# A change to a kernel

A Trainium2 kernel in Tile for eight cores. Each change is traced through the code before it is run; then its result is given, and at the end why.

## The reference

~~~python
import numpy as np
import jax
import jax.numpy as jnp
def _softmax(x, axis=-1):
    return jax.nn.softmax(x, axis=axis)
def _gelu(x):
    return jax.nn.gelu(x, approximate=True)
def _silu(x):
    return jax.nn.silu(x)
def _sigmoid(x):
    return jax.nn.sigmoid(x)
def _layernorm(x, axis=-1, eps=1e-05):
    m = jnp.mean(x, axis=axis, keepdims=True)
    v = jnp.var(x, axis=axis, keepdims=True)
    return (x - m) / jnp.sqrt(v + eps)
def _scatter_add(tgt, idx, src, axis=0):
    return tgt.at[idx].add(src)
def _segment_sum(src, seg, n):
    return jax.ops.segment_sum(src, seg, n)
kernel_name = 'mk_flamingo_gated_d1_seqx_r4_a6f72b'
def setup_float32(seed: int=0):
    np.random.seed(seed)
    _w = jnp.asarray
    def _rec_inputs():
        import jax
        import jax.numpy as jnp
        _rk = jax.random.key(0)
        x = -7.109e-05 + 0.9999 * jax.random.normal(jax.random.fold_in(_rk, 1), (4, 512, 512), jnp.float32)
        _lenS = 512 - jax.random.randint(jax.random.fold_in(_rk, 7), (4,), 0, max(1, 512 // 4) + 1, jnp.int32)
        _lenS2 = 512 - jax.random.randint(jax.random.fold_in(_rk, 8), (4,), 0, max(1, 512 // 4) + 1, jnp.int32)
        _ctx_512P = jax.random.normal(jax.random.fold_in(_rk, 11), (4, 16, 128), jnp.float32)
        _ctx_512c = jax.random.dirichlet(jax.random.fold_in(_rk, 511), 0.3 * jnp.ones((16,), jnp.float32), (4, 512))
        _ctx_512t = jnp.einsum('bsk,bkd->bsd', _ctx_512c, _ctx_512P)
        _ctx_512t = _ctx_512t * jax.lax.rsqrt(jnp.mean(jnp.square(_ctx_512t)) + 1e-12) * 0.953939
        ctx_512 = 2.81802e-05 + 1.00001 * (_ctx_512t + 0.3 * jax.random.normal(jax.random.fold_in(_rk, 611), (4, 512, 128), jnp.float32))
        _g = jax.random.normal(jax.random.fold_in(_rk, 9001), (2, 1), jnp.float32)
        _g = jnp.sign(_g) * jnp.maximum(jnp.abs(_g), 1.0) + (_g == 0) * 1.0
        g_xattn = _g[0]
        g_ffn = _g[1]
        return (x, ctx_512, g_xattn, g_ffn)
    x, ctx_512, g_xattn, g_ffn = _rec_inputs()
    def _L0_xattn_setup():
        import jax, jax.numpy as jnp
        import numpy as np
        EPS = 1e-06
        IMAGE_DIMS = 512
        key = jax.random.key(0)
        k1, k2, k3 = jax.random.split(key, 3)
        B, I, J, D = (16, 512, 512, 128)
        p = jax.random.normal(k1, (B, I, J), dtype=jnp.float32)
        k_v = jax.random.normal(k2, (B, J, D), dtype=jnp.float32)
        W_k = jax.random.normal(k3, (D, D), dtype=jnp.float32) * (1.0 / np.sqrt(D))
        b_k = jnp.zeros((D,), dtype=jnp.float32)
        ln_gamma = jnp.ones((J,), dtype=jnp.float32)
        ln_beta = jnp.zeros((J,), dtype=jnp.float32)
        return {'p': p, 'k_v': k_v, 'W_k': W_k, 'b_k': b_k, 'ln_gamma': ln_gamma, 'ln_beta': ln_beta}
    _L0_xattn_all = _L0_xattn_setup()
    _L0_xattn_in = {k: v for k, v in _L0_xattn_all.items() if k in ('W_k', 'b_k', 'ln_gamma', 'ln_beta')}
    del _L0_xattn_all
    def _L0_ffn_setup():
        import jax, jax.numpy as jnp
        import numpy as np
        B, S, H = (2, 256, 512)
        E, K, F = (8, 2, 352)
        N_SHARED = 2
        FS = F * N_SHARED
        ROUTED_SCALE = 1.0
        def _swiglu_mlp(x, wg, wu, wd):
            return jax.nn.silu(x @ wg.T) * (x @ wu.T) @ wd.T
        key = jax.random.key(0)
        ks = jax.random.split(key, 8)
        def w(k, shape, fan_in):
            return jax.random.normal(k, shape, jnp.float32) * (1.0 / np.sqrt(fan_in))
        return {'hidden_states': jax.random.normal(ks[0], (B, S, H), jnp.float32), 'gate_weight': w(ks[1], (E, H), H), 'w_gate': w(ks[2], (E, F, H), H), 'w_up': w(ks[3], (E, F, H), H), 'w_down': w(ks[4], (E, H, F), F), 'sw_gate': w(ks[5], (FS, H), H), 'sw_up': w(ks[6], (FS, H), H), 'sw_down': w(ks[7], (H, FS), FS)}
    _L0_ffn_all = _L0_ffn_setup()
    _L0_ffn_in = {k: v for k, v in _L0_ffn_all.items() if k in ('gate_weight', 'w_gate', 'w_up', 'w_down', 'sw_gate', 'sw_up', 'sw_down')}
    del _L0_ffn_all
    return {'x': x, 'ctx_512': ctx_512, 'g_xattn': g_xattn, 'g_ffn': g_ffn, 'L0_xattn_W_k': _L0_xattn_in['W_k'], 'L0_xattn_b_k': _L0_xattn_in['b_k'], 'L0_xattn_ln_gamma': _L0_xattn_in['ln_gamma'], 'L0_xattn_ln_beta': _L0_xattn_in['ln_beta'], 'L0_ffn_gate_weight': _L0_ffn_in['gate_weight'], 'L0_ffn_w_gate': _L0_ffn_in['w_gate'], 'L0_ffn_w_up': _L0_ffn_in['w_up'], 'L0_ffn_w_down': _L0_ffn_in['w_down'], 'L0_ffn_sw_gate': _L0_ffn_in['sw_gate'], 'L0_ffn_sw_up': _L0_ffn_in['sw_up'], 'L0_ffn_sw_down': _L0_ffn_in['sw_down']}
def reference_float32(x, ctx_512, g_xattn, g_ffn, L0_xattn_W_k, L0_xattn_b_k, L0_xattn_ln_gamma, L0_xattn_ln_beta, L0_ffn_gate_weight, L0_ffn_w_gate, L0_ffn_w_up, L0_ffn_w_down, L0_ffn_sw_gate, L0_ffn_sw_up, L0_ffn_sw_down):
    import jax
    import jax.numpy as jnp
    def _L0_xattn_ref(p, k_v, W_k, b_k, ln_gamma, ln_beta):
        import jax, jax.numpy as jnp
        import numpy as np
        EPS = 1e-06
        IMAGE_DIMS = 512
        kv = k_v @ W_k.T + b_k
        out = jnp.einsum('bij,bjd->bid', p, kv)
        scale = IMAGE_DIMS ** (-0.5)
        sim = jnp.einsum('bid,bjd->bij', out, kv) * scale
        mu = jnp.mean(sim, axis=-1, keepdims=True)
        var = jnp.var(sim, axis=-1, keepdims=True)
        sim = (sim - mu) * jax.lax.rsqrt(var + EPS) * ln_gamma + ln_beta
        attn = jax.nn.softmax(sim, axis=-1)
        return attn
    def _L0_ffn_ref(hidden_states, gate_weight, w_gate, w_up, w_down, sw_gate, sw_up, sw_down):
        import jax, jax.numpy as jnp
        import numpy as np
        B, S, H = (2, 256, 512)
        E, K, F = (8, 2, 352)
        N_SHARED = 2
        FS = F * N_SHARED
        ROUTED_SCALE = 1.0
        def _swiglu_mlp(x, wg, wu, wd):
            return jax.nn.silu(x @ wg.T) * (x @ wu.T) @ wd.T
        b, s, h = hidden_states.shape
        x = hidden_states.reshape(-1, h)
        T = x.shape[0]
        logits = x.astype(jnp.float32) @ gate_weight.astype(jnp.float32).T
        scores = jax.nn.softmax(logits, axis=-1)
        topk_w, topk_idx = jax.lax.top_k(scores, K)
        topk_w = topk_w / (jnp.sum(topk_w, axis=-1, keepdims=True) + 1e-20)
        topk_w = topk_w * ROUTED_SCALE
        cw = jnp.zeros((T, E), jnp.float32).at[jnp.arange(T)[:, None], topk_idx].add(topk_w)
        g = jax.nn.silu(jnp.einsum('th,efh->tef', x, w_gate)) * jnp.einsum('th,efh->tef', x, w_up)
        expert_out = jnp.einsum('tef,ehf->teh', g, w_down)
        y = jnp.einsum('te,teh->th', cw, expert_out).reshape(b, s, h)
        y = y + _swiglu_mlp(x, sw_gate, sw_up, sw_down).reshape(b, s, h)
        return y
    x = x + jnp.tanh(g_xattn[0]) * _L0_xattn_ref(_layernorm(x, axis=-1), ctx_512, L0_xattn_W_k, L0_xattn_b_k, L0_xattn_ln_gamma, L0_xattn_ln_beta)
    x = x + jnp.tanh(g_ffn[0]) * _L0_ffn_ref(_layernorm(x, axis=-1), L0_ffn_gate_weight, L0_ffn_w_gate, L0_ffn_w_up, L0_ffn_w_down, L0_ffn_sw_gate, L0_ffn_sw_up, L0_ffn_sw_down)
    return x
_drawn_inputs = setup_float32
def setup_float32(seed=0):
    import zlib
    import numpy as np
    out = dict(_drawn_inputs(seed))
    spreads = {'L0_xattn_b_k': (0.0, 2.0),
     'L0_xattn_ln_gamma': (1.0, 0.6),
     'L0_xattn_ln_beta': (0.0, 2.0)}
    factors = {'ctx_512': 3.975, 'L0_xattn_W_k': 8.0}
    for name, (base, spread) in spreads.items():
        noise = np.random.default_rng([zlib.crc32(name.encode()), seed]).standard_normal(out[name].shape)
        drawn = base * np.exp(spread * noise) if base else spread * noise
        out[name] = jnp.asarray(drawn.astype(out[name].dtype))
    for name, factor in factors.items():
        out[name] = (out[name] * factor).astype(out[name].dtype)
    return out
def setup_inputs():
    return {k: jnp.asarray(v).astype(jnp.bfloat16) for k, v in setup_float32(0).items()}
def reference(**inputs):
    out = reference_float32(**{k: v.astype(jnp.float32) for k, v in inputs.items()})
    return jax.tree.map(lambda v: v.astype(jnp.bfloat16), out)
~~~

## The kernel

This version passes the check below.

~~~python
from concourse import bass, mybir
from concourse.libnrt import (
    PhysicalAddress,
    get_dma_mask_from_physical,
    logical_to_physical_core_id,
)
F32 = mybir.dt.float32
BF = mybir.dt.bfloat16
I32 = mybir.dt.int32
ALU = mybir.AluOpType
ACTF = mybir.ActivationFunctionType
AX = mybir.AxisListType
C8 = ("core_a", "core_b", "hbm")
E, CAP = 8, 128
ROUND = 128
FT = (128, 128, 96)
S512 = 512 ** -0.5
def input_shard_spec():
    return {
        "x": (("core_a", "core_b"), "hbm", None),
        "ctx_512": (("core_a", "core_b"), None, None),
        "L0_ffn_w_gate": (C8, None, None),
        "L0_ffn_w_up": (C8, None, None),
        "L0_ffn_w_down": (C8, None, None),
        "L0_ffn_sw_gate": ("hbm", ("core_a", "core_b")),
        "L0_ffn_sw_up": ("hbm", ("core_a", "core_b")),
        "L0_ffn_sw_down": (("core_a", "core_b"), "hbm"),
    }
def flat(ap):
    n = len(ap.shape) - 1
    names = " ".join("abcd"[:n])
    return ap.rearrange(f"p {names} -> p ({names})") if n > 1 else ap
def flat8(ap):
    n = len(ap.shape) - 2
    names = " ".join("abcd"[:n])
    return ap.rearrange(f"p r {names} -> p r ({names})") if n > 1 else ap
def kernel(tc, ins, outs):
    with tc.sbuf_pool(name="sb", bufs=1) as sb, tc.psum_pool(name="pm", bufs=1) as pmm, tc.manual_schedule():
        body(tc, ins, outs[0], sb, pmm)
def body(tc, ins, out, sb, pmm):
    nc = tc.nc
    V, S, G, PE, SP = nc.vector, nc.scalar, nc.gpsimd, nc.tensor, nc.sync
    def tile(shape, dt, name):
        return sb.tile(shape, dt, name=name)
    mm = [pmm.tile([128, 512], F32, name=f"mm{i}") for i in range(5)]
    tw = pmm.tile([128, 512], F32, name="tw")
    acc = [pmm.tile([128, 512], F32, name=f"acc{i}") for i in range(2)]
    turn = [0]
    def bank():
        turn[0] += 1
        return mm[turn[0] % 5]
    def bf(t):
        return t[:].bitcast(BF)
    x_sb = tile([128, 2, 512], BF, "x_sb")
    ctx_sb = tile([128, 4, 128], BF, "ctx_sb")
    w_sb = tile([128, 128], BF, "w_sb")
    gb = tile([1, 2, 512], BF, "gb")
    gx = tile([128, 2], BF, "gx")
    gw_sb = tile([8, 512], BF, "gw_sb")
    sg_sb = tile([88, 4, 128], BF, "sg_sb")
    su_sb = tile([88, 4, 128], BF, "su_sb")
    sd_sb = tile([128, 352], BF, "sd_sb")
    wg_sb = tile([128, 3, 512], BF, "wg_sb")
    wu_sb = tile([128, 3, 512], BF, "wu_sb")
    wd_sb = tile([128, 4, 352], BF, "wd_sb")
    SP.dma_start(out=ctx_sb[:], in_=ins["ctx_512"][0].rearrange("(p m) c -> p m c", m=4))
    SP.dma_start(out=x_sb[:], in_=ins["x"][0].rearrange("(i p) h -> p i h", p=128))
    SP.dma_start(out=sg_sb[:], in_=ins["L0_ffn_sw_gate"].rearrange("(p m) h -> p m h", m=4))
    SP.dma_start(out=su_sb[:], in_=ins["L0_ffn_sw_up"].rearrange("(p m) h -> p m h", m=4))
    SP.dma_start(out=gb[:, 0, :], in_=ins["L0_xattn_ln_gamma"][:].unsqueeze(0))
    SP.dma_start(out=gb[:, 1, :], in_=ins["L0_xattn_ln_beta"][:].unsqueeze(0))
    SP.dma_start(out=sd_sb[:], in_=ins["L0_ffn_sw_down"][:, :])
    for m in range(3):
        for dst, nm in ((wg_sb, "L0_ffn_w_gate"), (wu_sb, "L0_ffn_w_up")):
            SP.dma_start(out=dst[0:FT[m], m, :], in_=ins[nm][0, 128 * m:128 * m + FT[m], :])
    SP.dma_start(out=wd_sb[:], in_=ins["L0_ffn_w_down"][0].rearrange("(c p) f -> p c f", p=128))
    ident = tile([128, 128], BF, "ident")
    onesm = tile([128, 128], BF, "onesm")
    ones1 = tile([128, 128], BF, "ones1")
    neg1 = tile([1, 128], BF, "neg1")
    nhalf = tile([128, 1], F32, "nhalf")
    phalf = tile([128, 1], F32, "phalf")
    warm = tile([128, 1], F32, "warm")
    nonem = tile([128, 1], BF, "nonem")
    utri = tile([128, 128], BF, "utri")
    iota = tile([128, 512], F32, "iota")
    iotab = tile([128, CAP], BF, "iotab")
    iotah = tile([128, 512], mybir.dt.float16, "iotah")
    gT = tile([128, 3, E * CAP], BF, "gT")
    yT = tile([128, 4, 512 + CAP], BF, "yT")
    xs = tile([128, 4, E * CAP], BF, "xs")
    mS = tile([128, 2, 352], BF, "mS")
    mSD = tile([128, 384], BF, "mSD")
    sb_su = tile([128, 3, 256], BF, "su")
    mG = [tile([128, 4, 2, fm], BF, f"mG{m}") for m, fm in enumerate(FT)]
    mD = [tile([128, 384], BF, f"mD{h}") for h in range(4)]
    aS = tile([128, 8, 2, 352], BF, "aS")
    aSD = tile([128, 8, 3, 128], BF, "aSD")
    aGt = [tile([128, 64 * fm + 128 - fm], BF, f"aG{m}") for m, fm in enumerate(FT)]
    aG = [t[:, 0:64 * fm].rearrange("p (r f) -> p r f", r=8) for t, fm in zip(aGt, FT)]
    aD = [tile([128, 8, 3, 128], BF, f"aD{h}") for h in range(4)]
    o_sb = tile([128, 4, 256], BF, "o_sb")
    o_all = tile([128, 4, 8, 256], BF, "o_all")
    V.memset(ident[:], 0.0)
    V.memset(nhalf[:], -0.5)
    V.memset(phalf[:], 0.5)
    V.memset(onesm[:], 1.0 / 512)
    V.memset(nonem[:], -1.0 / 512)
    V.memset(ones1[:], 1.0)
    V.memset(neg1[:], -1.0)
    V.memset(acc[0][96:128, 128:192], 0.0)
    V.memset(aGt[2][:, 64 * 96:], 0.0)
    for n in (3, 4, 1):
        V.memset(mm[n][:], 0.0)
    S.activation(warm[:], nhalf[:], ACTF.Exp)
    for n in (2, 0):
        S.activation(mm[n][:], nhalf[:, 0:1].to_broadcast([128, 512]), ACTF.Copy, scale=0.0)
    G.affine_select(out=ident[:], in_=ident[:], compare_op=ALU.not_equal, fill=1.0, base=0,
                    pattern=[[-1, 128]], channel_multiplier=1)
    G.dma_start(out=w_sb[:], in_=ins["L0_xattn_W_k"][:, :])
    G.dma_start(out=gx[:, 0:1], in_=ins["g_xattn"][:].unsqueeze(0).to_broadcast([128, 1]))
    G.dma_start(out=gx[:, 1:2], in_=ins["g_ffn"][:].unsqueeze(0).to_broadcast([128, 1]))
    G.dma_start(out=gw_sb[:], in_=ins["L0_ffn_gate_weight"][:, :])
    pieces = [(flat(mS[:]), flat8(aS[:]))] + [(flat(mG[m][:]), aG[m]) for m in range(3)] + \
        [(mD[h][:], flat8(aD[h][:])) for h in range(2)] + [(mSD[:], flat8(aSD[:]))] + \
        [(mD[h][:], flat8(aD[h][:])) for h in range(2, 4)]
    with tc.collective(replica_groups=[list(range(8))], shared_outs=[a for _, a in pieces] + [o_all[:]],
                       sems=len(pieces) + 6) as cc:
        def gather(n):
            m_, a_ = pieces[n]
            inc = cc.remote_dma_broadcast_einops(a_, m_, remote_sem=cc.sems[n], repeat="R p f -> S p R f")
            cc.wait_inc(cc.sems[n], inc, acquire=[a_])
        for _ in range(17):
            PE.matmul(acc[1][:, 0:128], onesm[:], ones1[:], start=True, stop=True)
        xT = tile([128, 4, 256], BF, "xT")
        p_x = [bf(bank()), bf(bank())]
        xv = x_sb[:].rearrange("p i (q m) -> p i m q", m=4)
        def x_T(u):
            for m in range(2):
                for i in range(2):
                    PE.transpose(p_x[u][:, m * 256 + i * 128:m * 256 + i * 128 + 128], xv[:, i, 2 * u + m, :], ident[:])
            S.copy(xT[:, 2 * u:2 * u + 2, :].rearrange("p a b -> p (a b)"), p_x[u][:, 0:512])
        p_mean = bank()
        for m in range(4):
            PE.matmul(p_mean[:, 128:129], ctx_sb[:, m, :], nonem[:], start=(m == 0), stop=(m == 3))
        for m in range(4):
            PE.matmul(p_mean[:, 0:128], onesm[:], ctx_sb[:, m, :], start=(m == 0), stop=(m == 3))
        cmean = tile([128, 129], F32, "cmean")
        V.tensor_copy(cmean[:], p_mean[:, 0:129])
        p_c = bf(bank())
        for m in range(4):
            PE.transpose(p_c[:, m * 128:(m + 1) * 128], ctx_sb[:, m, :], ident[:])
        ctxcT = tile([128, 512], BF, "ctxcT")
        S.activation(ctxcT[:].rearrange("c (p m) -> c m p", m=4), p_c[:, 0:512].rearrange("c (m p) -> c m p", m=4),
                     ACTF.Identity, bias=cmean[:, 128:129])
        ctxc = tile([128, 4, 128], BF, "ctxc")
        V.tensor_tensor(ctxc[:], ctx_sb[:], cmean[:, 0:128].unsqueeze(1).to_broadcast([128, 4, 128]), ALU.subtract)
        x_T(0)
        p_a = bank()
        PE.matmul(p_a[:, 0:128], w_sb[:], w_sb[:], start=True, stop=True)
        a_sb = tile([128, 128], BF, "a_sb")
        V.tensor_copy(a_sb[:], p_a[:, 0:128])
        st = [tile([128, 6], F32, f"st{i}") for i in range(2)]
        mv = [tile([128, 2], F32, f"mv{i}") for i in range(2)]
        epsb = [tile([128, 1], F32, f"epsb{i}") for i in range(2)]
        m2 = [tile([128, 1], F32, f"m2{i}") for i in range(2)]
        nb = [tile([128, 1], F32, f"nb{i}") for i in range(2)]
        V.bn_stats(st[0][:], x_sb[:, 0, :])
        x_T(1)
        p_u, p_ac = mm[0], acc[0]
        PE.matmul(p_ac[:], a_sb[:], ctxcT[:], start=True, stop=True)
        acT = tile([128, 512], BF, "acT")
        V.tensor_copy(acT[:], p_ac[:])
        ngam, nbet = tile([128, 512], BF, "ngam"), mm[2]
        PE.matmul(mm[1][:], neg1[:], gb[:, 0, :], start=True, stop=True)
        S.copy(ngam[:], mm[1][:])
        for m in range(4):
            PE.matmul(p_u[:, 0:256], ctxc[:, m, :], xT[:, m, :], start=(m == 0), stop=(m == 3))
        uT = tile([128, 256], BF, "uT")
        V.tensor_copy(uT[:], p_u[:, 0:256])
        p = bf(tw)
        for q, t in enumerate((sg_sb, su_sb)):
            for m in range(4):
                o = q * 352 + m * 88
                PE.transpose(p[:, o:o + 88], t[:, m, :], ident[0:88, 0:88])
        S.copy(mS[:].rearrange("c q (p m) -> c q m p", m=4), p[:, 0:704].rearrange("c (q m p) -> c q m p", q=2, m=4))
        gather(0)
        PE.matmul(nbet[:], neg1[:], gb[:, 1, :], start=True, stop=True)
        acTg = tile([128, 512], BF, "acTg")
        V.tensor_tensor(acTg[:], p_ac[:], ngam[:], ALU.mult)
        tg = tile([128, 2], F32, "tg")
        S.activation(tg[:], gx[:], ACTF.Tanh)
        tgx, tgf = tg[:, 0:1], tg[:, 1:2]
        def stats(i):
            V.bn_aggr(mv[i][:], st[i][:])
            V.tensor_scalar(epsb[i][:], mv[i][:, 1:2], 1e-5, 512e-6, ALU.add, ALU.mult)
        stats(0)
        V.bn_stats(st[1][:], x_sb[:, 1, :])
        stats(1)
        def gate_up_T(m, t):
            fm = FT[m]
            p = bf(t)
            for k in range(4):
                for q, w in enumerate((wg_sb, wu_sb)):
                    o = (k * 2 + q) * fm
                    PE.transpose(p[:, o:o + fm], w[0:fm, m, k * 128:(k + 1) * 128], ident[0:fm, 0:fm])
            return flat(mG[m][:]), p[:, 0:8 * fm]
        def down_T(src, dst, t, o):
            p = bf(t)
            for m, fm in enumerate(FT):
                PE.transpose(p[0:fm, o + m * 128:o + (m + 1) * 128], src[:, 128 * m:128 * m + fm], ident[:])
            return dst[:], p[:, o:o + 384]
        p_s = [mm[3], mm[4]]
        p_g = [mm[1], mm[0]]
        p_w = mm[3]
        turn[0] = 0
        def spin(n, t=p_w):
            for _ in range(n):
                PE.matmul(t[:], a_sb[:], acT[:], start=True, stop=True)
        for t, w in ((p_s, acT), (p_g, acTg)):
            for i in range(2):
                PE.matmul(t[i][:], uT[:, i * 128:(i + 1) * 128], w[:], start=True, stop=True)
        dG = [gate_up_T(m, (acc[1], tw, acc[0])[m]) for m in range(3)]
        zt = [tile([128, 512], F32, f"zt{i}") for i in range(2)]
        ssq = [tile([128, 1], F32, f"ssq{i}") for i in range(2)]
        sd = [tile([128, 1], F32, f"sd{i}") for i in range(2)]
        r = [tile([128, 1], F32, f"r{i}") for i in range(2)]
        for i in range(2):
            S.activation(xs[:, i, 0:512], p_s[i][:], ACTF.Square, scale=S512, accum_out=ssq[i][:])
        for i in range(2):
            G.tensor_tensor(ssq[i][:], ssq[i][:], epsb[i][:], ALU.add)
            G.tensor_tensor(sd[i][:], ssq[i][:], phalf[:], ALU.pow)
            S.activation(zt[i][:], nbet[:], ACTF.Identity, scale=sd[i][:])
        V.tensor_copy(dG[0][0][:, 0:512], dG[0][1][:, 0:512])
        V.reciprocal(r[0][:], sd[0][:])
        V.tensor_copy(dG[0][0][:, 512:1024], dG[0][1][:, 512:1024])
        gather(1)
        G.affine_select(out=utri[:], in_=ones1[:], compare_op=ALU.is_gt, fill=0.0, base=0,
                        pattern=[[1, 128]], channel_multiplier=-1)
        G.iota(iota[:], pattern=[[1, 512]], base=0, channel_multiplier=0, allow_small_or_imprecise_dtypes=True)
        G.tensor_scalar_add(iotab[:], iota[:, 0:CAP], 1.0)
        G.tensor_copy(iotah[:], iota[:])
        ex = [tile([128, 512], F32, f"ex{i}") for i in range(2)]
        x2 = tile([128, 2, 512], F32, "x2")
        xhi = tile([128, 2, 512], BF, "xhi")
        xlo = tile([128, 2, 512], BF, "xlo")
        xhT = tile([128, 4, 256], BF, "xhT")
        xlT = tile([128, 4, 256], BF, "xlT")
        nmx = [tile([128, 1], F32, f"mx{i}") for i in range(2)]
        sm = [tile([128, 1], F32, f"sm{i}") for i in range(2)]
        rs = [tile([128, 1], F32, f"rs{i}") for i in range(2)]
        var = [tile([128, 1], F32, f"var{i}") for i in range(2)]
        r2 = [tile([128, 1], F32, f"r2{i}") for i in range(2)]
        nm = [tile([128, 1], F32, f"nm{i}") for i in range(2)]
        def top(i):
            V.tensor_tensor_reduce(zt[i][:], p_g[i][:], zt[i][:], r[i][:], 3.0e38, ALU.add, ALU.min, nmx[i][:])
            S.activation(ex[i][:], zt[i][:], ACTF.Exp, scale=-1.0, bias=nmx[i][:], accum_out=sm[i][:])
        def ratio(i):
            V.reciprocal(rs[i][:], sm[i][:])
            V.tensor_mul(rs[i][:], rs[i][:], tgx)
        def residual(i):
            V.scalar_tensor_tensor(x2[:, i, :], ex[i][:], rs[i][:], x_sb[:, i, :], ALU.mult, ALU.add)
        def square(i):
            S.activation(xs[:, 2 + i, 0:512], x2[:, i, :], ACTF.Square, scale=S512, bias=nb[i][:], accum_out=var[i][:])
        def rstd(i):
            G.tensor_scalar(r2[i][:], var[i][:], 1e-5, None, ALU.add)
            G.tensor_tensor(r2[i][:], r2[i][:], nhalf[:], ALU.pow)
        def norm(i):
            V.tensor_scalar(xhi[:, i, :], x2[:, i, :], m2[i][:], r2[i][:], ALU.subtract, ALU.mult)
        def norm32(i):
            S.activation(ex[i][:], x2[:, i, :], ACTF.Identity, scale=r2[i][:], bias=nm[i][:])
        def shift(i):
            V.scalar_tensor_tensor(nm[i][:], m2[i][:], -1.0, r2[i][:], ALU.mult, ALU.mult)
        p_h = [bf(bank()), bf(bank())]
        def xhi_T(i):
            for k in range(4):
                PE.transpose(p_h[i][:, k * 128:(k + 1) * 128], xhi[:, i, k * 128:(k + 1) * 128], ident[:])
        def xh_evac(i):
            V.tensor_copy(xhT[:, :, i * 128:(i + 1) * 128],
                          p_h[i][:, 0:512].rearrange("p (k t) -> p k t", k=4))
        def part(d, a, b):
            S.copy(d[0][:, a:b], d[1][:, a:b])
        dD = [down_T(wd_sb[:, h, :], mD[h], acc[1], 384 * h) for h in range(2)]
        spin(4)
        top(0)
        V.reciprocal(r[1][:], sd[1][:])
        top(1)
        for i in range(2):
            V.scalar_tensor_tensor(m2[i][:], tgx, 1.0 / 512, mv[i][:, 0:1], ALU.mult, ALU.add)
        for i in range(2):
            V.tensor_scalar(nb[i][:], m2[i][:], -S512, None, ALU.mult)
        dSD = down_T(sd_sb, mSD, mm[2], 512)
        part(dG[1], 0, 512)
        ratio(0)
        residual(0)
        square(0)
        spin(8)
        ratio(1)
        residual(1)
        square(1)
        V.tensor_copy(dG[1][0][:, 512:1024], dG[1][1][:, 512:1024])
        dD += [down_T(wd_sb[:, 2 + h, :], mD[2 + h], tw, 384 * h) for h in range(2)]
        gwT = tile([128, 4, 8], BF, "gwT")
        p_gw = bf(tw)[:, 1024 - 32:1024]
        for k in range(4):
            PE.transpose(p_gw[:, k * 8:(k + 1) * 8], gw_sb[:, k * 128:(k + 1) * 128], ident[0:8, 0:8])
        rstd(0)
        rstd(1)
        gather(2)
        shift(0)
        norm(0)
        spin(1)
        xhi_T(0)
        norm32(0)
        S.copy(*dSD)
        xh_evac(0)
        shift(1)
        norm(1)
        norm32(1)
        S.activation(warm[:], var[1][:], ACTF.Silu)
        G.memset(gT[96:128, 2, :], 0.0)
        for h in range(4):
            G.memset(yT[:, h, :], 0.0)
        gs = tile([128, 6, 256], BF, "gs")
        aSDv = aSD[:].rearrange("p (c s) t h -> p s t c h", s=2)
        sl = [tile([128, 512], BF, f"sl{i}") for i in range(4)]
        nsl = [0]
        su = sb_su
        def silu(pg, rows):
            nsl[0] = (nsl[0] + 1) % 4
            o = sl[nsl[0]][0:rows, 0:pg.shape[1]]
            S.activation(o, pg[0:rows, :], ACTF.Silu)
            return o
        def shared(ft, i, between=None):
            n = FT[ft]
            b = bank()
            for q in range(2):
                if q and between:
                    between()
                for half in range(2):
                    o = q * 256 + half * 128
                    for k in range(4):
                        PE.matmul(b[0:n, o:o + 128], aS[:, 2 * k + half, q, ft * 128:ft * 128 + n],
                                  xhT[:, k, i * 128:(i + 1) * 128], start=(k == 0), stop=(k == 3))
            s_ = silu(b[:, 0:256], n)
            o = gs[0:n, 2 * ft:2 * ft + 2, i * 128:(i + 1) * 128]
            u = b[0:n, 256:512]
            eng = V
            if i == 1:
                S.copy(su[0:n, ft, :], u)
                u, eng = su[0:n, ft, :], G
            return lambda: eng.tensor_tensor(o, s_.rearrange("p (a b) -> p a b", a=2),
                                             u.rearrange("p (a b) -> p a b", a=2), ALU.mult)
        p_l = bf(bank())
        def xlo_T(i):
            for k in range(4):
                PE.transpose(p_l[:, i * 512 + k * 128:i * 512 + (k + 1) * 128], xlo[:, i, k * 128:(k + 1) * 128],
                             ident[:])
        def low(i):
            V.tensor_tensor(xlo[:, i, :], ex[i][:], xhi[:, i, :], ALU.subtract)
        mul00 = shared(0, 0)
        low(0)
        xhi_T(1)
        xlo_T(0)
        low(1)
        xh_evac(1)
        xlo_T(1)
        V.tensor_copy(xlT[:].rearrange("p k (i t) -> p i k t", i=2), p_l.rearrange("p (i k t) -> p i k t", i=2, k=4))
        V.tensor_copy(flat(gwT[:]), p_gw)
        mul10 = shared(1, 0)
        mul00()
        S.copy(*dG[2])
        gather(3)
        p_lg = acc[1][:, 400:416]
        for i in range(2):
            for n, src in enumerate((xhT, xlT)):
                for k in range(4):
                    PE.matmul(p_lg[:, i * 8:i * 8 + 8], src[:, k, i * 128:(i + 1) * 128], gwT[:, k, :],
                              start=(n == 0 and k == 0), stop=(n == 1 and k == 3))
        mul20 = shared(2, 0)
        lg = tile([128, 2, 8], F32, "lg")
        V.tensor_copy(flat(lg[:]), p_lg)
        m8 = tile([128, 2, 8], F32, "m8")
        i8 = tile([128, 2, 8], mybir.dt.uint32, "i8")
        for i in range(2):
            V.max(out=m8[:, i, :], in_=lg[:, i, :])
        for i in range(2):
            V.max_index(out=i8[:, i, :], in_max=m8[:, i, :], in_values=lg[:, i, :])
        els = tile([128, 2, 2, 2, 8], F32, "els")
        es = els[:, 0]
        iota8 = iota[:, 0:8].unsqueeze(1).unsqueeze(1).to_broadcast([128, 2, 2, 8])
        pick = i8[:, :, 0:2].rearrange("p i s -> p s i").unsqueeze(3).to_broadcast([128, 2, 2, 8])
        for q, op in enumerate((ALU.is_equal, ALU.is_gt)):
            V.tensor_tensor(els[:, q], iota8, pick, op)
        mx2 = tile([128, 2, 2, 8], BF, "mx2")
        V.tensor_tensor(mx2[:].rearrange("p i q e -> p q i e"), els[:, :, 0], els[:, :, 1], ALU.add)
        dd = tile([128, 2, 8], F32, "dd")
        V.tensor_tensor(dd[:], m8[:], m8[:, :, 0:1].to_broadcast([128, 2, 8]), ALU.subtract)
        th = tile([128, 2, 8], F32, "th")
        S.activation(flat(th[:]), flat(dd[:]), ACTF.Tanh, scale=0.5)
        mul10()
        p_pos = acc[1][:, 416:448]
        def positions():
            PE.matmul(p_pos[:, 0:8], utri[:], mx2[:, 0, 0, :], start=True, stop=True)
            PE.matmul(p_pos[:, 8:16], ones1[:], mx2[:, 0, 0, :], start=True, stop=False)
            PE.matmul(p_pos[:, 8:16], utri[:], mx2[:, 1, 0, :], start=False, stop=True)
            for i in range(2):
                PE.matmul(p_pos[:, 16:32], ones1[:], mx2[:, i].rearrange("p a b -> p (a b)"),
                          start=(i == 0), stop=(i == 1))
        mul01 = shared(0, 1, positions)
        mul11 = shared(1, 1)
        P = tile([128, 2, 8, CAP], BF, "P")
        pc = p_pos[:, 0:16].rearrange("p (i e) -> p i e", i=2)
        pmb = tile([128, 2, 8], BF, "pmb")
        V.scalar_tensor_tensor(pmb[:], pc, 1.0, mx2[:, :, 0, :], ALU.add, ALU.mult)
        pmf = tile([128, 8], F32, "pmf")
        V.scalar_tensor_tensor(pmf[:], pc[:, 1, :], 1.0, mx2[:, 1, 0, :], ALU.add, ALU.mult)
        tab = tile([1, 24], I32, "tab")
        V.tensor_scalar(tab[:, 0:8], p_pos[0:1, 16:24], 1.0, float(ROUND), ALU.max, ALU.min)
        S.copy(*dD[0])
        S.copy(*dD[1])
        for i, hf in ((0, 0), (1, 0), (0, 1)):
            V.tensor_tensor(P[:, i, 4 * hf:4 * hf + 4], iotab[:].unsqueeze(1).to_broadcast([128, 4, CAP]),
                            pmb[:, i, 4 * hf:4 * hf + 4].unsqueeze(2).to_broadcast([128, 4, CAP]), ALU.is_equal)
        for e in range(4, 8):
            G.tensor_scalar(P[:, 1, e, :], iotab[:], pmf[:, e:e + 1], None, ALU.is_equal)
        pos = tile([128, 32], F32, "pos")
        over = tile([1, 1], F32, "over")
        pv = pos[:, 0:16].rearrange("p (i e) -> p i e", i=2)
        el = tile([128, 2, 8], F32, "el")
        hm = tile([128, 2, 8], F32, "hm")
        mul20()
        gather(4)
        gather(5)
        mul01()
        mul11()
        _, cnts = nc.values_load_multi_w_load_instructions(
            tab[0:1, 0:8], engines=[mybir.EngineType.PE], min_val=1, max_val=ROUND,
            skip_runtime_bounds_check_because="the table is clamped to this range where it is written")
        srs = [PE.shape_register(e) for e in range(8)]
        for e0, e1 in ((0, 3), (3, 6), (6, 8)):
            PE.move_shape(srs[e0:e1], [[(1, cnts[e])] for e in range(e0, e1)])
        for hf in range(2):
            if hf:
                mul21 = shared(2, 1)
                mul21()
                gather(6)
            for k in range(4):
                p_d = bank()
                for ee in range(4):
                    e = 4 * hf + ee
                    for i in range(2):
                        PE.matmul(p_d[:, ee * CAP:(ee + 1) * CAP].shape_from_register(srs[e]),
                                  xhi[:, i, k * 128:(k + 1) * 128], P[:, i, e, :].shape_from_register(srs[e]),
                                  start=(i == 0), stop=(i == 1), skip_group_check=True)
                (S.copy, V.tensor_copy)[k % 2](xs[:, k, hf * 512:(hf + 1) * 512], p_d[:])
        V.tensor_copy(tab[:, 8:16], p_pos[0:1, 24:32])
        V.tensor_copy(pos[:], p_pos)
        V.tensor_reduce(over[:], p_pos[0:1, 16:24], AX.X, ALU.max)
        V.tensor_scalar(tab[:, 16:17], over[:], float(ROUND), None, ALU.is_gt)
        V.tensor_scalar(hm[:], th[:], -1.0, 1.0, ALU.mult, ALU.add)
        V.tensor_scalar_add(el[:], th[:], 1.0)
        V.reciprocal(hm[:], hm[:])
        def gate_up(m, hf, by_pool=False):
            fm = FT[m]
            pg, pu = bank(), bank()
            for q, dst in enumerate((pg, pu)):
                for ee in range(4):
                    e = 4 * hf + ee
                    for k in range(4):
                        w0 = ((e * 4 + k) * 2 + q) * fm
                        PE.matmul(dst[:, ee * CAP:(ee + 1) * CAP].shape_from_register(srs[e]),
                                  aGt[m][:, w0:w0 + 128],
                                  xs[:, k, e * CAP:(e + 1) * CAP].shape_from_register(srs[e]),
                                  start=(k == 0), stop=(k == 3), skip_group_check=True)
            s_ = silu(pg, fm)
            o = gT[0:fm, m, hf * 512:(hf + 1) * 512]
            if by_pool:
                u = sb_su[0:fm, 0:2, :].rearrange("p a b -> p (a b)")
                S.copy(u, pu[0:fm, :])
                G.tensor_tensor(o, s_[0:fm, :], u, ALU.mult)
            else:
                V.tensor_tensor(o, s_[0:fm, :], pu[0:fm, :], ALU.mult)
        Wm = tile([128, 2, 512], BF, "Wm")
        wab = [zt[i // 2][:].bitcast(BF)[:, 512 * (i % 2):512 * (i % 2) + 512] for i in range(4)]
        def weigh(i):
            for s in range(2):
                V.tensor_scalar(wab[2 * i + s], iotah[:], gp[:, s, i:i + 1], wm[:, s, i:i + 1],
                                        ALU.is_equal, ALU.mult)
        def weigh_add(i):
            G.tensor_add(Wm[:, i, :], wab[2 * i], wab[2 * i + 1])
        pm2 = tile([128, 2, 8], BF, "pm2")
        wt = tile([128, 2, 2, 8], F32, "wt")
        def second_round(ba, bb):
            bas = xlT[:, :, 0:128]
            gas = xlT[:, 0:3, 128:256]
            P2 = P[:, :, 0, :]
            V.tensor_scalar_add(pm2[:], pmb[:], -float(ROUND))
            V.tensor_tensor(wt[:].rearrange("p s i e -> p (s i) e"), es[:].rearrange("p s i e -> p (s i) e"),
                            wv[:].rearrange("p s i -> p (s i)").unsqueeze(2).to_broadcast([128, 4, 8]), ALU.mult)
            V.tensor_tensor(wt[:, 0], wt[:, 0], wt[:, 1], ALU.add)
            with tc.For_i(0, 8, 1) as e:
                V.tensor_tensor(P2, iotab[:].unsqueeze(1).to_broadcast([128, 2, CAP]),
                                pm2[:, :, bass.ds(e, 1)].to_broadcast([128, 2, CAP]), ALU.is_equal)
                for k in range(4):
                    for i in range(2):
                        PE.matmul(ba[:, k * CAP:(k + 1) * CAP], xhi[:, i, k * 128:(k + 1) * 128], P2[:, i, :],
                                  start=(i == 0), stop=(i == 1), skip_group_check=True)
                V.tensor_copy(bas, ba[:].rearrange("p (k n) -> p k n", k=4))
                for m, fm in enumerate(FT):
                    for q, t in enumerate((ba, bb)):
                        for k in range(4):
                            PE.matmul(t[0:fm, m * CAP:(m + 1) * CAP],
                                      aGt[m][:, bass.ds(e * (8 * fm) + (k * 2 + q) * fm, fm)], bas[:, k, :],
                                      start=(k == 0), stop=(k == 3), skip_group_check=True)
                for r, c0, c1 in ((128, 0, 2), (96, 2, 3)):
                    S.activation(sl[0][0:r, c0 * CAP:c1 * CAP], ba[0:r, c0 * CAP:c1 * CAP], ACTF.Silu)
                    V.tensor_tensor(gas[0:r, c0:c1, :],
                                    sl[0][0:r, c0 * CAP:c1 * CAP].rearrange("p (m n) -> p m n", n=CAP),
                                    bb[0:r, c0 * CAP:c1 * CAP].rearrange("p (m n) -> p m n", n=CAP), ALU.mult)
                for h in range(4):
                    for m, fm in enumerate(FT):
                        PE.matmul(ba[:, h * 128:(h + 1) * 128], gas[0:fm, m, :],
                                  aD[h][0:fm, bass.ds(e, 1), m, :], start=(m == 0), stop=(m == 2),
                                  skip_group_check=True)
                V.tensor_copy(xlo[:, 0, :], ba[:])
                V.tensor_tensor(P2, P2, wt[:, 0, :, bass.ds(e, 1)].to_broadcast([128, 2, CAP]), ALU.mult)
                for i in range(2):
                    PE.transpose(bf(bb)[:, i * 128:(i + 1) * 128], P2[:, i, :], ident[:])
                V.tensor_copy(xlo[:, 1, 0:256], bf(bb)[:, 0:256])
                for i, t in enumerate((ba, bb)):
                    PE.matmul(t[:], xlo[:, 1, i * 128:(i + 1) * 128], xlo[:, 0, :], start=True, stop=True)
                    V.scalar_tensor_tensor(x2[:, i, :], t[:], tgf, x2[:, i, :], ALU.mult, ALU.add)
        y = tile([128, 4, 512], BF, "y")
        WT = tile([128, 4, 256], BF, "WT")
        def down(h, hf):
            p_y = bank()
            for ee in range(4):
                e = 4 * hf + ee
                for m in range(3):
                    PE.matmul(p_y[:, ee * CAP:(ee + 1) * CAP].shape_from_register(srs[e]),
                              aD[h][:, e, m, :],
                              gT[:, m, e * CAP:(e + 1) * CAP].shape_from_register(srs[e]),
                              start=(m == 0), stop=(m == 2), skip_group_check=True)
            return p_y
        def pack(h, hf, p_y, ees=range(4)):
            for ee in ees:
                e = 4 * hf + ee
                (V.tensor_copy, S.copy)[h % 2](yT[:, h, bass.ds(offs[h % 2][e], CAP)],
                                               p_y[:, ee * CAP:(ee + 1) * CAP])
        def unpack(h):
            p = bf(tw if h == 2 else bank())[:, 0:512]
            for s in range(4):
                PE.transpose(p[:, s * 128:(s + 1) * 128], yT[:, h, s * 128:(s + 1) * 128], ident[:])
            (V.tensor_copy, S.copy)[h % 2](y[:, :, h * 128:(h + 1) * 128], p.rearrange("p (s t) -> p s t", s=4))
        def combine(h):
            for i in range(2):
                for s in range(4):
                    PE.matmul(acc[i][:, h * 128:(h + 1) * 128], WT[:, s, i * 128:(i + 1) * 128],
                              y[:, s, h * 128:(h + 1) * 128], start=False, stop=(s == 3), skip_group_check=True)
        def finish(c):
            for i in range(2):
                V.scalar_tensor_tensor(o_sb[:, 2 * c + i, :], acc[i][:, c * 256:(c + 1) * 256], tgf,
                                       x2[:, i, c * 256:(c + 1) * 256], ALU.mult, ALU.add)
        def shared_down(c, rows=(0, 1)):
            for i in rows:
                for t in range(6):
                    n = FT[t // 2]
                    PE.matmul(acc[i][:, c * 256:(c + 1) * 256], gs[0:n, t, i * 128:(i + 1) * 128],
                              aSDv[0:n, t % 2, t // 2, 2 * c:2 * c + 2], start=(t == 0), stop=False,
                              skip_group_check=True)
        z8 = tile([128, 2], F32, "z8")
        den = tile([128, 2], F32, "den")
        wv = tile([128, 2, 2], F32, "wv")
        t1 = tile([128, 2, 2, 8], F32, "t1")
        t2 = tile([128, 2, 2, 8], F32, "t2")
        lp = tile([128, 2, 2], F32, "lp")
        op = tile([128, 2, 2], F32, "op")
        gp = tile([128, 2, 2], F32, "gp")
        wm = tile([128, 2, 2], F32, "wm")
        gate_up(0, 0)
        V.tensor_mul(el[:], el[:], hm[:])
        V.tensor_tensor(t1[:, 0], es[:, 0], pv, ALU.mult)
        V.tensor_reduce(z8[:], el[:], AX.X, ALU.add)
        V.tensor_tensor(t1[:, 1], es[:, 1], pv, ALU.mult)
        V.scalar_tensor_tensor(den[:], z8[:], 1e-20, el[:, :, 1], ALU.mult, ALU.add)
        V.tensor_tensor(t2[:].rearrange("p a b e -> p (a b) e"), es[:].rearrange("p a b e -> p (a b) e"),
                        pos[:, 24:32].unsqueeze(1).to_broadcast([128, 4, 8]), ALU.mult)
        gate_up(1, 0, True)
        S.copy(*dD[2])
        S.copy(*dD[3])
        gather(7)
        V.tensor_scalar_add(den[:], den[:], 1.0)
        V.tensor_reduce(lp[:], t1[:], AX.X, ALU.add)
        V.reciprocal(wv[:, 0, :], den[:])
        V.tensor_reduce(op[:], t2[:], AX.X, ALU.add)
        V.tensor_mul(wv[:, 1, :], wv[:, 0, :], el[:, :, 1])
        V.tensor_add(gp[:], lp[:], op[:])
        V.scalar_tensor_tensor(wm[:], lp[:], float(ROUND), wv[:], ALU.is_lt, ALU.mult)
        weigh(0)
        gate_up(0, 1)
        weigh(1)
        weigh_add(0)
        gate_up(1, 1, True)
        weigh_add(1)
        gather(8)
        _, flag = nc.values_load_multi_w_load_instructions(
            tab[0:1, 16:17], min_val=0, max_val=1, skip_runtime_bounds_check_because="the result of a comparison")
        offs = []
        for eng in (mybir.EngineType.DVE, mybir.EngineType.Activation):
            _, o = nc.values_load_multi_w_load_instructions(
                tab[0:1, 8:16], engines=[eng], min_val=0, max_val=512,
                skip_runtime_bounds_check_because="prefix sums of at most 512 assignments")
            offs.append(o)
        gate_up(2, 0)
        gate_up(2, 1)
        p00 = down(0, 0)
        p10 = down(1, 0)
        p01 = down(0, 1)
        p11 = down(1, 1)
        p_wt = bf(tw)
        for s in range(4):
            for i in range(2):
                PE.transpose(p_wt[:, s * 256 + i * 128:s * 256 + (i + 1) * 128], Wm[:, i, s * 128:(s + 1) * 128],
                             ident[:])
        pack(0, 0, p00)
        pack(1, 0, p10)
        pack(0, 1, p01)
        pack(1, 1, p11)
        V.tensor_copy(flat(WT[:]), p_wt)
        with tc.If(flag[0] != 0, preferred_fallthrough_block=False):
            second_round(mm[(turn[0] + 1) % 5], tw)
        shared_down(0, (0,))
        unpack(0)
        shared_down(0, (1,))
        unpack(1)
        p20 = down(2, 0)
        p21 = down(2, 1)
        pack(2, 0, p20)
        combine(0)
        p30 = down(3, 0)
        p31 = down(3, 1)
        combine(1)
        finish(0)
        pack(2, 1, p21)
        pack(3, 0, p30)
        pack(3, 1, p31)
        shared_down(1)
        unpack(2)
        unpack(3)
        combine(2)
        combine(3)
        finish(1)
        ov = out[:, :, :].rearrange("b (q i p) (c h) -> p c i (b q) h", q=2, i=2, p=128, c=2)
        whole, lo, hi = slice(0, 128), slice(0, 64), slice(64, 128)
        parts = [(0, whole), (1, whole), (2, lo), (2, hi), (3, lo), (3, hi)]
        for arm in tc.SwitchCoreId([mybir.EngineType.Pool, mybir.EngineType.SP]):
            me = arm.logical % 8
            here = int(arm) % 128
            phys = [logical_to_physical_core_id(arm.logical - me + k, arm.node_id_4 & 1, trn_type="TRN2")
                    for k in range(8)]
            to = PhysicalAddress.from_phys(phys[0], node_id=arm.node_id_4)
            for j, (n, r) in enumerate(parts):
                s = cc.sems[len(pieces) + j]
                if me:
                    cc.remote_dma(o_all[r, n, me], o_sb[r, n], remote_sem=s, pid=to.pnc, routing_id=to.rid,
                                  dma_engine_mask=get_dma_mask_from_physical(here, phys[0]))
                else:
                    if n % 2 == 0 and r.start == 0:
                        for i in range(2):
                            SP.dma_start(out=ov[:, n // 2, i, 0], in_=o_sb[:, n + i])
                    cc.wait_entry_barrier(synchronizes=[o_all[r, n]])
                    total = sum(bin(get_dma_mask_from_physical(phys[k], here)).count("1") for k in range(1, 8))
                    cc.wait_inc(s, total, acquire=[o_all[r, n, 1:8]])
                    SP.dma_start(out=ov[r, n // 2, n % 2, 1:8], in_=o_all[r, n, 1:8])
~~~

## The check

Each version is built for the chip and then run in the instruction-level simulator with its race detector on. The run must end, and the outputs must be finite and agree with the reference within bounds. A version can fail by a data race, a semaphore race, a deadlock, NaN or inf, wrong values, a read of memory that it has not written, or a refusal by the build. The simulator fills memory that was never written with NaN and refuses most reads of bytes that still belong to an earlier tile. Tile gives a tile its slot at its first write; tiles of one tag take their slots in the order in which the code first writes them, while other ready work may be reordered; a deadlock over slots is found when the kernel is built.

## Change 1, to the kernel above

~~~diff
--- before.py
+++ after.py
@@ -172,12 +172,6 @@
         acT = tile([128, 512], BF, "acT")
         V.tensor_copy(acT[:], p_ac[:])
         ngam, nbet = tile([128, 512], BF, "ngam"), mm[2]
-        PE.matmul(mm[1][:], neg1[:], gb[:, 0, :], start=True, stop=True)
-        S.copy(ngam[:], mm[1][:])
-        for m in range(4):
-            PE.matmul(p_u[:, 0:256], ctxc[:, m, :], xT[:, m, :], start=(m == 0), stop=(m == 3))
-        uT = tile([128, 256], BF, "uT")
-        V.tensor_copy(uT[:], p_u[:, 0:256])
         p = bf(tw)
         for q, t in enumerate((sg_sb, su_sb)):
             for m in range(4):
@@ -185,18 +179,20 @@
                 PE.transpose(p[:, o:o + 88], t[:, m, :], ident[0:88, 0:88])
         S.copy(mS[:].rearrange("c q (p m) -> c q m p", m=4), p[:, 0:704].rearrange("c (q m p) -> c q m p", q=2, m=4))
         gather(0)
-        PE.matmul(nbet[:], neg1[:], gb[:, 1, :], start=True, stop=True)
-        acTg = tile([128, 512], BF, "acTg")
-        V.tensor_tensor(acTg[:], p_ac[:], ngam[:], ALU.mult)
-        tg = tile([128, 2], F32, "tg")
-        S.activation(tg[:], gx[:], ACTF.Tanh)
-        tgx, tgf = tg[:, 0:1], tg[:, 1:2]
+        for m in range(4):
+            PE.matmul(p_u[:, 0:256], ctxc[:, m, :], xT[:, m, :], start=(m == 0), stop=(m == 3))
+        uT = tile([128, 256], BF, "uT")
+        V.tensor_copy(uT[:], p_u[:, 0:256])
+        PE.matmul(mm[1][:], neg1[:], gb[:, 0, :], start=True, stop=True)
+        S.copy(ngam[:], mm[1][:])
         def stats(i):
             V.bn_aggr(mv[i][:], st[i][:])
             V.tensor_scalar(epsb[i][:], mv[i][:, 1:2], 1e-5, 512e-6, ALU.add, ALU.mult)
         stats(0)
         V.bn_stats(st[1][:], x_sb[:, 1, :])
         stats(1)
+        acTg = tile([128, 512], BF, "acTg")
+        V.tensor_tensor(acTg[:], p_ac[:], ngam[:], ALU.mult)
         def gate_up_T(m, t):
             fm = FT[m]
             p = bf(t)
@@ -220,6 +216,8 @@
         for t, w in ((p_s, acT), (p_g, acTg)):
             for i in range(2):
                 PE.matmul(t[i][:], uT[:, i * 128:(i + 1) * 128], w[:], start=True, stop=True)
+            if w is acT:
+                PE.matmul(nbet[:], neg1[:], gb[:, 1, :], start=True, stop=True)
         dG = [gate_up_T(m, (acc[1], tw, acc[0])[m]) for m in range(3)]
         zt = [tile([128, 512], F32, f"zt{i}") for i in range(2)]
         ssq = [tile([128, 1], F32, f"ssq{i}") for i in range(2)]
@@ -227,6 +225,9 @@
         r = [tile([128, 1], F32, f"r{i}") for i in range(2)]
         for i in range(2):
             S.activation(xs[:, i, 0:512], p_s[i][:], ACTF.Square, scale=S512, accum_out=ssq[i][:])
+        tg = tile([128, 2], F32, "tg")
+        S.activation(tg[:], gx[:], ACTF.Tanh)
+        tgx, tgf = tg[:, 0:1], tg[:, 1:2]
         for i in range(2):
             G.tensor_tensor(ssq[i][:], ssq[i][:], epsb[i][:], ALU.add)
             G.tensor_tensor(sd[i][:], ssq[i][:], phalf[:], ALU.pow)
@@ -235,6 +236,10 @@
         V.reciprocal(r[0][:], sd[0][:])
         V.tensor_copy(dG[0][0][:, 512:1024], dG[0][1][:, 512:1024])
         gather(1)
+        for i in range(2):
+            V.scalar_tensor_tensor(m2[i][:], tgx, 1.0 / 512, mv[i][:, 0:1], ALU.mult, ALU.add)
+        for i in range(2):
+            V.tensor_scalar(nb[i][:], m2[i][:], -S512, None, ALU.mult)
         G.affine_select(out=utri[:], in_=ones1[:], compare_op=ALU.is_gt, fill=0.0, base=0,
                         pattern=[[1, 128]], channel_multiplier=-1)
         G.iota(iota[:], pattern=[[1, 512]], base=0, channel_multiplier=0, allow_small_or_imprecise_dtypes=True)
@@ -278,19 +283,12 @@
         def xh_evac(i):
             V.tensor_copy(xhT[:, :, i * 128:(i + 1) * 128],
                           p_h[i][:, 0:512].rearrange("p (k t) -> p k t", k=4))
-        def part(d, a, b):
-            S.copy(d[0][:, a:b], d[1][:, a:b])
         dD = [down_T(wd_sb[:, h, :], mD[h], acc[1], 384 * h) for h in range(2)]
         spin(4)
         top(0)
         V.reciprocal(r[1][:], sd[1][:])
         top(1)
-        for i in range(2):
-            V.scalar_tensor_tensor(m2[i][:], tgx, 1.0 / 512, mv[i][:, 0:1], ALU.mult, ALU.add)
-        for i in range(2):
-            V.tensor_scalar(nb[i][:], m2[i][:], -S512, None, ALU.mult)
         dSD = down_T(sd_sb, mSD, mm[2], 512)
-        part(dG[1], 0, 512)
         ratio(0)
         residual(0)
         square(0)
@@ -298,7 +296,7 @@
         ratio(1)
         residual(1)
         square(1)
-        V.tensor_copy(dG[1][0][:, 512:1024], dG[1][1][:, 512:1024])
+        V.tensor_copy(*dG[1])
         dD += [down_T(wd_sb[:, 2 + h, :], mD[2 + h], tw, 384 * h) for h in range(2)]
         gwT = tile([128, 4, 8], BF, "gwT")
         p_gw = bf(tw)[:, 1024 - 32:1024]
@@ -309,7 +307,6 @@
         gather(2)
         shift(0)
         norm(0)
-        spin(1)
         xhi_T(0)
         norm32(0)
         S.copy(*dSD)
@@ -420,6 +417,8 @@
         S.copy(*dD[0])
         S.copy(*dD[1])
         for i, hf in ((0, 0), (1, 0), (0, 1)):
+            if hf:
+                mul20()
             V.tensor_tensor(P[:, i, 4 * hf:4 * hf + 4], iotab[:].unsqueeze(1).to_broadcast([128, 4, CAP]),
                             pmb[:, i, 4 * hf:4 * hf + 4].unsqueeze(2).to_broadcast([128, 4, CAP]), ALU.is_equal)
         for e in range(4, 8):
@@ -429,7 +428,6 @@
         pv = pos[:, 0:16].rearrange("p (i e) -> p i e", i=2)
         el = tile([128, 2, 8], F32, "el")
         hm = tile([128, 2, 8], F32, "hm")
-        mul20()
         gather(4)
         gather(5)
         mul01()
@@ -558,8 +556,8 @@
                 for s in range(4):
                     PE.matmul(acc[i][:, h * 128:(h + 1) * 128], WT[:, s, i * 128:(i + 1) * 128],
                               y[:, s, h * 128:(h + 1) * 128], start=False, stop=(s == 3), skip_group_check=True)
-        def finish(c):
-            for i in range(2):
+        def finish(c, rows=(0, 1)):
+            for i in rows:
                 V.scalar_tensor_tensor(o_sb[:, 2 * c + i, :], acc[i][:, c * 256:(c + 1) * 256], tgf,
                                        x2[:, i, c * 256:(c + 1) * 256], ALU.mult, ALU.add)
         def shared_down(c, rows=(0, 1)):
@@ -567,7 +565,7 @@
                 for t in range(6):
                     n = FT[t // 2]
                     PE.matmul(acc[i][:, c * 256:(c + 1) * 256], gs[0:n, t, i * 128:(i + 1) * 128],
-                              aSDv[0:n, t % 2, t // 2, 2 * c:2 * c + 2], start=(t == 0), stop=False,
+                              aSDv[0:n, t % 2, t // 2, 2 * c:2 * c + 2], start=(t == 0 and c == 0), stop=False,
                               skip_group_check=True)
         z8 = tile([128, 2], F32, "z8")
         den = tile([128, 2], F32, "den")
@@ -629,7 +627,7 @@
         pack(1, 1, p11)
         V.tensor_copy(flat(WT[:]), p_wt)
         with tc.If(flag[0] != 0, preferred_fallthrough_block=False):
-            second_round(mm[(turn[0] + 1) % 5], tw)
+            second_round(mm[(turn[0] + 4) % 5], tw)
         shared_down(0, (0,))
         unpack(0)
         shared_down(0, (1,))
@@ -637,23 +635,24 @@
         p20 = down(2, 0)
         p21 = down(2, 1)
         pack(2, 0, p20)
+        pack(2, 1, p21)
+        shared_down(1, (0,))
         combine(0)
         p30 = down(3, 0)
         p31 = down(3, 1)
-        combine(1)
-        finish(0)
-        pack(2, 1, p21)
         pack(3, 0, p30)
         pack(3, 1, p31)
-        shared_down(1)
+        combine(1)
+        finish(0, (1, 0))
         unpack(2)
+        shared_down(1, (1,))
         unpack(3)
         combine(2)
         combine(3)
         finish(1)
         ov = out[:, :, :].rearrange("b (q i p) (c h) -> p c i (b q) h", q=2, i=2, p=128, c=2)
         whole, lo, hi = slice(0, 128), slice(0, 64), slice(64, 128)
-        parts = [(0, whole), (1, whole), (2, lo), (2, hi), (3, lo), (3, hi)]
+        parts = [(1, whole), (0, whole), (2, lo), (2, hi), (3, lo), (3, hi)]
         for arm in tc.SwitchCoreId([mybir.EngineType.Pool, mybir.EngineType.SP]):
             me = arm.logical % 8
             here = int(arm) % 128
@@ -666,9 +665,9 @@
                     cc.remote_dma(o_all[r, n, me], o_sb[r, n], remote_sem=s, pid=to.pnc, routing_id=to.rid,
                                   dma_engine_mask=get_dma_mask_from_physical(here, phys[0]))
                 else:
-                    if n % 2 == 0 and r.start == 0:
-                        for i in range(2):
-                            SP.dma_start(out=ov[:, n // 2, i, 0], in_=o_sb[:, n + i])
+                    if j % 2 == 0 and n != 3:
+                        for i in ((1, 0), (0, 1))[n // 2]:
+                            SP.dma_start(out=ov[:, n // 2, i, 0], in_=o_sb[:, 2 * (n // 2) + i])
                     cc.wait_entry_barrier(synchronizes=[o_all[r, n]])
                     total = sum(bin(get_dma_mask_from_physical(phys[k], here)).count("1") for k in range(1, 8))
                     cc.wait_inc(s, total, acquire=[o_all[r, n, 1:8]])
~~~

### Trace

1. Hunks in order.
- Prologue: the `ngam` matmul (`mm[1]`), `p_u` (`mm[0]`), the `nbet` matmul (`mm[2]`), `acTg` and `tg` move later.
- The `nbet` matmul moves inside the score loop, under `if w is acT`.
- `tg` goes after the Squares; `m2`/`nb` go after `gather(1)`.
- `part` goes, and `V.tensor_copy(*dG[1])` copies all of `tw`.
- `spin(1)` goes.
- `mul20()` moves into the P loop.
- `finish` gains `rows`.
- `shared_down` uses `start=(t == 0 and c == 0)`.
- `second_round` takes `mm[(turn[0] + 4) % 5]`.
- The tail is reordered around `acc[0]`, `acc[1]` and `yT`.
- `parts` swaps entries 0 and 1, and core 0's own stores get a new condition.

2. Prologue banks. `bank()` before the reset gives p_x = mm[1], mm[2]; p_mean = mm[3]; p_c = mm[4]; p_a = mm[0]. `p_u` in mm[0] follows the `a_sb` copy. The `ngam` matmul in mm[1] follows the `x_T(0)` copy. `nbet` in mm[2] follows the `x_T(1)` copy. The number of `bank()` calls is unchanged, so rotation does not shift.

3. Is each moved value still written before its first read? `uT` and `ngam` are written before `acTg` and the score loop. `acTg` reads `p_ac` (acc[0]), and its overwriter `gate_up_T(2, acc[0])` is traced after it. `p_g` = mm[1], mm[0] is overwritten only after the `ngam` and `uT` copies. `nbet` is written in the loop's first trip, before `S.activation(zt[i][:], nbet[:], ...)`. `acTg`'s operands are one PSUM and one SBUF tensor, which suits VectorE. All are written in time.

4. Could the moved `tg` form a wait cycle? ScalarE runs Square 0, Square 1, Tanh, then zt. zt waits for GpSimd's `sd`, which waits for `ssq` and `epsb`; `epsb` comes from `stats`, earlier on VectorE. VectorE's new `m2` waits for Tanh, which waits only for `gx`. `nb` precedes `square(0)`, and `m2` precedes `shift` and `norm`. The edges all run forward, so there is no cycle.

5. `dG[1]` in `tw`. All 1024 bf16 columns are transposed before the copy. The copy precedes `down_T(..., tw, 384*h)`, the `p_gw` transposes and `gather(2)`. No other call of `part` remains. Removing `spin(1)` removes one write of mm[3], whose content equals that of the earlier spins; mm[3] next becomes `p_l`, fully written by eight transposes.

6. `dSD` reads rows 96-127 of mm[2] that its third transpose leaves alone. Those columns are bf16 768:896, which are fp32 384:448 of `nbet`. `nbet` is -1 times a bf16 beta, so each fp32 low half is zero and no NaN pattern can appear. The last writer there is still `nbet`, despite its move.

7. `mul20`. The loop trips are (0,0), (1,0), (0,1); `if hf` holds once. It reads `sl[3]` and mm[1] (turn 6). Silu slots run 1, 2, 3, 0, 1, so slot 3 is next rewritten by `gate_up(0, 0)` (after slot 2 for `shared(2, 1)`). Bank mm[1] is next taken at turn 11, in the xs loop, after the multiply. `gs` is first read in `shared_down`. This closes.

8. The serious question: does `start=False` on c=1's first matmul add to stale sums? acc[1] columns 400:448 held logits and positions, and both banks held earlier results in 256:512. For row 0 the sequence is `shared_down(0, (0,))` with start at t=0, then `shared_down(1, (0,))`. The Trainium skill's PSUM page states that `first_mm` clears the bits of the whole 2 KiB bank over the quadrants written, not just the output's columns. The output has 128 partitions, so all four quadrants clear. Trips t=0..5 of c=0 set bits only in columns 0:256. Then c=1, t=0 finds 256:512 clear and overwrites; t=1..5 accumulate.

9. Does anything set bits in 256:512 between? For acc[0]: nothing does. For acc[1]: `combine(0)` writes 0:128 and `combine(1)` 128:256, then `shared_down(1, (1,))` follows. Nothing else targets acc after the opening start, since `second_round` uses mm and `tw` and is before `shared_down(0, ...)`. Conversely, row 0's early `shared_down(1, (0,))` does not clear the bits of columns 0:256, because c=1 never sets start; `combine(0)` still adds to them. The altered flag is what makes the early placement sound.

10. Bank sharing between engines: `finish(0, (1, 0))` reads acc[1] 0:256 then acc[0], while PE next writes acc[1] 256:512 and later `combine(2)` writes both. The finish is traced first, and same-bank accesses of two engines within one tensor are serialized, so PE waits.

11. `second_round` bank. With turn T after `p11`: p00 = T-3, p10 = T-2, p01 = T-1, p11 = T. T+4 mod 5 is p01's bank. Is p01 still needed? `pack(0, 1, p01)` is traced before the `If`, and nothing reads p01 after it. That bank is next taken by p21 (T+4 after unpacks T+1, T+2 and p20 T+3). Columns p21 leaves unwritten hold either what that bank held before p01 or the last full fp32 matmul into `ba`, finite both ways. Inside, `ba` and `bb` are mm and `tw`, distinct; `p_wt` in `tw` is copied to WT before.

12. Tail rotation: p30 = T+5 ≡ T (p11, packed), p31 = T+6 ≡ T+1 (unpack 0, copied), unpack(2) in `tw`, unpack(3) = T+7 ≡ T+2 (unpack 1, copied). yT row 2: pack(2,0) then pack(2,1), both VectorE, keeping the tail-overwrite order; row 3 likewise on ScalarE. VectorE waits: unpack 0, pack 2, finish(0), unpack 2. PE reaches `combine(1)` after p31, which needs only unpack 0's copy; ScalarE's unpack 1 copy precedes pack 3. No cycle.

13. Output. j=0 has n=1, giving i=1,0 with `o_sb[:, 0+i]`; j=2 has n=2, giving i=0,1 with `o_sb[:, 2+i]`; j=4 is n=3 and excluded; odd j are excluded. All four pieces are stored once. Every core indexes `cc.sems[len(pieces) + j]` by the same list, so sender and waiter agree, with six semaphores for six parts. `o_sb[:, 0]` and `o_sb[:, 1]` are both written by `finish(0, (1, 0))` beforehand.

14. Weighing: no fault was found. The riskiest new access is c=1's matmul without start in `shared_down`, closed by the whole-bank bit clear of `start=(t == 0 and c == 0)` in c=0 for the same `acc[i]`. The next riskiest is the reuse of p01's bank, closed by `pack(0, 1, p01)` ahead of the `If`. The forecast is that the version passes.

Verdict before the run: it passes the check (chance of passing: 90 in 100).

### Result

The version passed the check.

## Why change 1 passed

A near version gave wrong values:

~~~text
AssertionError: relative error 2.823576e-01 > 2e-2
assert 0.282357550636388 < 0.02
~~~

From that version to this one (the hunks that bear on the fault; 5 others are left out):

~~~diff
--- before.py
+++ after.py
@@ -566,5 +566,5 @@
                     n = FT[t // 2]
                     PE.matmul(acc[i][:, c * 256:(c + 1) * 256], gs[0:n, t, i * 128:(i + 1) * 128],
-                              aSDv[0:n, t % 2, t // 2, 2 * c:2 * c + 2], start=(t == 0), stop=False,
+                              aSDv[0:n, t % 2, t // 2, 2 * c:2 * c + 2], start=(t == 0 and c == 0), stop=False,
                               skip_group_check=True)
         z8 = tile([128, 2], F32, "z8")
@@ -643,8 +643,8 @@
         pack(3, 0, p30)
         pack(3, 1, p31)
+        combine(1)
+        finish(0, (1, 0))
+        unpack(2)
         shared_down(1, (1,))
-        unpack(2)
-        combine(1)
-        finish(0)
         unpack(3)
         combine(2)
~~~

The riskiest place is `shared_down(1, (0,))` placed ahead of `combine(0)`. At that point `acc[0]` columns 0:256 hold the shared expert's sum, still to be added to by `combine`, whose matmuls all use `start=False`.

The deciding rule comes from the Trainium skill's PSUM page: a first-flag matmul clears the written-bits of the whole 2 KiB bank over the quadrants it writes, and a later matmul without the flag overwrites where the bit is clear. `start=(t == 0 and c == 0)` gives each bank one start. It clears columns 256:512 too, so the c=1 group overwrites at its first matmul and leaves the bits of 0:256 set.

The near version had `start=(t == 0)`. Its c=1 start on `acc[0]` cleared the bits of 0:256, so `combine(0)` and `combine(1)` overwrote the shared sum there. On `acc[1]`, `shared_down(1, (1,))` stood before `combine(1)`, so columns 128:256 lost theirs. The values stay finite, which fits "relative error 2.823576e-01 > 2e-2"; the message names no element, so the location is likely, not shown.

In the first kernel the same `start=(t == 0)` was harmless because `shared_down(1)` followed `finish(0)`. Moving `combine(1)` and `finish(0, (1, 0))` ahead protects `acc[1]`; only the new flag protects `acc[0]`.

On a chip. No chip run of this version is shown, and a pass in the simulator leaves that open.

The trace in hindsight. The forecast was right. Steps 8 and 9 decided it: whole-bank clearing by the c=0 start, and no second start to clear columns 0:256 before `combine(0)`. The near version's wrong values fit that reasoning. In the simulator, the pass settles the doubts over the moved `tg`, the later `nbet` matmul and the tail's waits. Whether the run entered `second_round` is not printed, so step 11's case of a taken branch rests on the code.

To carry over. When a matmul group is moved ahead of another group's remaining `start=False` matmuls in the same PSUM bank and quadrants, check that it issues no start there, and that an earlier start already cleared the bits of its own columns and nothing has set them since.
